# A change to a kernel

A Trainium2 kernel in raw Bass. Each change is traced through the code before it is run; then its result is given, and at the end why.

## The inputs

From the reference program:

~~~python
kernel_name = 'mk_cond_seq_d2_seqx_r8_2ebdb4'
~~~

The reference program's inputs, by name, type and shape:

~~~text
x: float32 [8, 128, 144]
cond_1152: float32 [8, 144]
L0_cond_W_qkv: float32 [144, 432]
L0_cond_b_qkv: float32 [432]
L0_cond_W_proj: float32 [144, 144]
L0_cond_b_proj: float32 [144]
L0_cond_W_fc1: float32 [144, 576]
L0_cond_b_fc1: float32 [576]
L0_cond_W_fc2: float32 [576, 144]
L0_cond_b_fc2: float32 [144]
L0_cond_W_ada: float32 [144, 864]
L0_cond_b_ada: float32 [864]
L1_cond_qkv_w: float32 [144, 432]
L1_cond_qkv_b: float32 [432]
L1_cond_out_w: float32 [144, 144]
L1_cond_out_b: float32 [144]
L1_cond_w1: float32 [144, 576]
L1_cond_b1: float32 [576]
L1_cond_w2: float32 [576, 144]
L1_cond_b2: float32 [144]
L1_cond_ada_w: float32 [144, 864]
L1_cond_ada_b: float32 [864]
~~~

## The kernel

This version passes the check below. Parts that the changes do not touch are left out, as marked.

~~~python
import concourse.bass as bass
from concourse import mybir
from contextlib import ExitStack
def dit_two_blocks(nc, x, cond_t, w_ada, w_qkv, w_proj, w_fc1, w_fc2, marks, out):
    F32 = mybir.dt.float32
    F32R = mybir.dt.float32r
    ALU = mybir.AluOpType
    ACT = mybir.ActivationFunctionType
    AX = mybir.AxisListType
    B, T, C = x.shape
    L = w_qkv.shape[0]
    P = 128
    H = 16
    D = C // H
    R = C - P
    F = w_fc1.shape[2]
    MT = -(-F // P)
    FR = F - (MT - 1) * P
    HP = P // 4
    G = H // 4
    GB = 4
    NG = B // GB
    BANK = 512
    HALF = H * T // 2
    ODD = D + 1
    EPS = 1e-6
    SCALE = 1.0 / 3.0
    ADA = 6 * C
    AC = ADA // 4
    LO_R, HI_R, ONES, LO_A = C, C + R, C + 2 * R, 2 * P
    MAX_HI, MAX_LO = 3 * D, 3 * D + 1
    ctx = ExitStack()
    with ctx:
        def sb(name, shape, dt=F32):
            return ctx.enter_context(nc.sbuf_tensor(name, shape, dt))
        def sem(name):
            return ctx.enter_context(nc.semaphore(name))
        X = sb("X", [P, B, C])
# ... lines 39 to 69 left out
        HS = sb("HS", [P, 2, 3 * P], F32R)
        HT = sb("HT", [P, 3, T], F32R)
        HTM = sb("HTM", [P, NG, 3, GB * T], F32R)
        QK = sb("QK", [P, 3, 2 * (H * HP + 3 * D)], F32R)
        V = sb("V", [P, 4, H * HP])
        KT = sb("KT", [P, 3, G * T], F32R)
# ... lines 76 to 79 left out
        OT = sb("OT", [P, 2 * T])
# ... lines 81 to 86 left out
        GE = sb("GE", [P, NG, MT, GB * T])
        S1 = ctx.enter_context(nc.psum_tensor("S1", [P, 2 * BANK], F32))
        S2 = ctx.enter_context(nc.psum_tensor("S2", [P, 2 * BANK], F32))
        b4, b5, b6, b7 = (ctx.enter_context(nc.psum_tensor(f"bank{i}", [P, BANK], F32)) for i in (4, 5, 6, 7))
        fc1_bank = [S1[:, 0:BANK], S1[:, BANK:], S2[:, 0:BANK], S2[:, BANK:]]
        ada_bank = [fc1_bank[0], b4]
        first_mods_bank = [b6, b7, b4]
        ada_dram = nc.dram_tensor("ada_scratch", (L, HP, ADA), F32, kind="Internal").ap()
        x_in = [sem("x_first_in"), sem("x_second_in"), sem("x_rest_in")]
# ... lines 96 to 118 left out
        silu_e = sem("silu_e")
        silu_done = sem("silu_done")
        ident_ready = sem("ident_ready")
        ada_mm = sem("ada_mm")
        ada_ready = sem("ada_ready")
        masked = sem("masked")
        wq_hi = sem("wq_hi")
        wq_ready = sem("wq_ready")
        w1_hi = sem("w1_hi")
        w1_ready = sem("w1_ready")
        stats_done = sem("stats_done")
        scaled = sem("scaled")
        rstd_done = sem("rstd_done")
        h_ready = sem("h_ready")
        hs_hi = sem("hs_hi")
        hs_lo = sem("hs_lo")
        t1_done = sem("t1_done")
        ht_evac = sem("ht_evac")
        qkv_done = sem("qkv_done")
        split_done = sem("split_done")
        lo_done = sem("lo_done")
        tk_done = sem("tk_done")
        tq_done = sem("tq_done")
        kt_evac = sem("kt_evac")
        q1_evac = sem("q1_evac")
        s1_done = [sem("s1a_done"), sem("s1b_done")]
        max_done = [sem("maxa_done"), sem("maxb_done")]
        nm_done = sem("nm_done")
        t3_done = sem("t3_done")
        q2_evac = sem("q2_evac")
        s2_done = [sem("s2a_done"), sem("s2b_done")]
        exp_done = [sem("expa_done"), sem("expb_done")]
        pv_done = [sem("pva_done"), sem("pvb_done")]
        ot_evac = sem("ot_evac")
        t4_done = sem("t4_done")
        norm_done = sem("norm_done")
        t5_done = sem("t5_done")
        o_evac = sem("o_evac")
        proj_done = sem("proj_done")
        mul_done = sem("mul_done")
        x1_done = sem("x1_done")
# ... lines 160 to 164 left out
        def fc2_bank(l, b):
            return b7 if l == L - 1 and b % 2 else b4
        def ht_bank(q):
            return fc1_bank[3] if q == 1 else b5
        def s1_bank(b, half):
            return S2 if b == 0 and half == 1 else S1
        def heads(ap):
            return ap.rearrange("p (h r) -> p h r", r=HP)
        def plane(n, k):
            return QK[:, n % 3, k * (H * HP + 2 * D):k * (H * HP + 2 * D) + H * HP]
        def both(n, q_at, k_at, columns):
            step = H * HP + 2 * D + k_at - q_at
            pair = QK[:, n % 3, q_at:q_at + 2 * step].rearrange("p (k c) -> p k c", k=2)[:, :, 0:H * HP]
            return pair.rearrange("p k (h r) -> p k h r", r=HP)[:, :, :, 0:columns]
        def by_row(ap):
            return ap.rearrange("p (g j r) -> p j g r", r=HP, g=G)
        FIRST, LAST = -3, B + 1
        def norms(i):
            if i < B - 4:
                return [i + 3]
            return {B - 4: [B - 1, B], B: [i + 4, i + 5], B + 1: [i + 5]}.get(i, [i + 4])
        def split_norms(i):
            return (norms(i), []) if i == B else (norms(i)[0:1], norms(i)[1:])
        FIRST_NORMS = 3
        def k_on_scalar(b):
            return b > GB
        def transposes(i):
            return norms(i - 1) if i > FIRST else []
        block = ctx.enter_context(nc.Block())
        @block.sync
        def _(sp):
            def load(to, frm, s):
                sp.dma_start(to, frm).then_inc(s, 16)
            def load_split(raw, w, l, n, s):
                load(raw[:, 0, 0:n], w[l, 0:P, :], s)
                load(raw[0:w.shape[1] - P, 1, 0:n], w[l, P:, :], s)
            def load_ada(l, half):
                cols = slice(half * 3 * C, (half + 1) * 3 * C)
                load(wada[:, l, 0, cols], w_ada[l, 0:P, cols], wada_in[2 * l + half])
            def store_ada(l):
                sp.wait_ge(ada_ready, l + 1)
                load(ada_dram[l, :, :].rearrange("b (g c) -> g b c", g=4), ada[:, l, :], ada_out[l])
            def load_mods(mod, l, b0, b1, half, s):
                load(mod[:, b0:b1, :],
                     ada_dram[l, b0:b1, half * 3 * C:(half + 1) * 3 * C].partition_broadcast(P), s)
            def load_qkv(l):
                if l > 0:
                    sp.wait_ge(wq_ready, l)
                    sp.wait_ge(wq_rest_ready, 1)
                load_split(raw_q, w_qkv, l, 3 * C, raw_q_in)
            def load_proj(l):
                if l > 0:
                    sp.wait_ge(proj_done, B * l)
                else:
                    sp.wait_ge(wp_cleared, 1)
                load(wp[:, 0, :], w_proj[l, 0:P, :], wp_in)
                load(wp[0:R + 1, 1, :], w_proj[l, P:C + 1, :], wp_in)
            def load_fc1(l):
                if l > 0:
                    sp.wait_ge(w1_ready, l)
                load_split(raw_1, w_fc1, l, F, raw_1_in)
            def load_fc2(l):
                if l > 0:
                    sp.wait_ge(fc2_done, B * l)
                load(w2[:, 0:MT - 1, :], w_fc2[l, 0:(MT - 1) * P, :].rearrange("(m p) c -> p m c", p=P), w2_in)
                load(w2[0:FR + 1, MT - 1, :], w_fc2[l, (MT - 1) * P:F + 1, :], w2_in)
            def load_mod1(l):
                sp.wait_ge(ada_out[l], 16)
                if l > 0:
                    sp.wait_ge(mul_done, B * (l - 1) + GB)
                for k, (b0, b1) in enumerate(((0, 2), (2, 4), (4, B))):
                    if l > 0 and b1 == B:
                        sp.wait_ge(mul_done, B * l)
                    load_mods(MOD1, l, b0, b1, 0, mod1_in[k])
            def load_mod2(l, pair):
                if l > 0 and pair == 0:
                    sp.wait_ge(mul2_done, B * l)
                load_mods(MOD2, l, 2 * pair, 2 * pair + 2, 1, mod2_in[pair])
# ... lines 243 to 261 left out
            for l in range(L):
                for b in range(B):
                    sp.wait_ge(kt_evac, B * l + b + 1)
                    if b == 2:
                        load_fc2(l)
# ... lines 267 to 279 left out
        def _(pool):
            steps, masks = [0], [0]
            def link(ins):
                steps[0] += 1
                ins.then_inc(pool_step, 1)
                pool.wait_ge(pool_step, steps[0])
            def low_weights(l, part, raw, w, n, hi, ready, first=0, end=None):
                pieces = [slice(c, min(c + P, n)) for c in range(0, n, P)][first:end]
                if part == 0:
                    pool.wait_ge(hi, 2 * l + 1)
                    for c in pieces:
                        last = nc.gpsimd.tensor_scalar(split_lo[:, c], split_hi[:, c].bitcast(F32), low_row, 1.0,
                                                       ALU.mult, ALU.mult)
                    last.then_inc(masked, 1)
                elif part == 1:
                    masks[0] += 1
                    pool.wait_ge(masked, masks[0])
                    for c in pieces:
                        nc.gpsimd.tensor_tensor(w[:, 2, c], raw[:, 1, c], split_lo[:, c], ALU.subtract)
                else:
                    pool.wait_ge(hi, 2 * l + 2)
                    for c in pieces:
                        last = nc.gpsimd.tensor_tensor(w[:, 1, c], raw[:, 0, c], w[:, 0, c].bitcast(F32), ALU.subtract)
                    if end is None:
                        last.then_inc(ready, 1)
            def low_weights_first():
                n = 3 * C
                pool.wait_ge(wq_hi, 1)
                for c in range(0, n, C):
                    last = nc.gpsimd.tensor_tensor(wq[:, 1, c:c + C], raw_q[:, 0, c:c + C], wq[:, 0, c:c + C].bitcast(F32),
                                                   ALU.subtract)
                last.then_inc(wq_ready, 1)
            def inv_std(q):
                pool.wait_ge(stats_done, q + 1)
                link(nc.gpsimd.tensor_scalar(veps[:, q % 2:q % 2 + 1], mv[:, q % 2, 1:2], 1.0, EPS, ALU.mult, ALU.add))
                nc.gpsimd.tensor_tensor(rstd[:, q % 2:q % 2 + 1], veps[:, q % 2:q % 2 + 1], mhalf[:],
                                        ALU.pow).then_inc(rstd_done, 1)
            def modulate(q, l, b):
                k = slice(q % 2, q % 2 + 1)
                pool.wait_ge(rstd_done, q + 1)
                link(nc.gpsimd.tensor_scalar(shift0[:, k], mv[:, q % 2, 0:1], rstd[:, k], -1.0, ALU.mult, ALU.mult))
                link(nc.gpsimd.tensor_scalar(h1[:], X[:, b, :], rstd[:, k], shift0[:, k], ALU.mult, ALU.add))
                pool.wait_ge(mod1_in[min(b // 2, 2)], 16 * (l + 1))
                link(nc.gpsimd.tensor_tensor(h2[:], h1[:], MOD1[:, b, C:2 * C], ALU.mult))
                nc.gpsimd.tensor_tensor(hf[:, q % 2, :], h2[:], MOD1[:, b, 0:C], ALU.add).then_inc(h_ready, 1)
            def low_part(q):
                hs, h = HS[:, q % 2, :], hf[:, q % 2, :]
                pool.wait_ge(hs_hi, q + 1)
                nc.gpsimd.tensor_tensor(hs[:, LO_A:LO_A + P], h[:, 0:P], hs[:, 0:P].bitcast(F32), ALU.subtract)
                nc.gpsimd.tensor_tensor(hs[:, LO_R:LO_R + R], h[:, P:C], hs[:, P:C].bitcast(F32), ALU.subtract)
                nc.gpsimd.tensor_copy(hs[:, HI_R:HI_R + R], hs[:, P:C].bitcast(F32)).then_inc(hs_lo, 1)
            def add_residual(n, b):
                pool.wait_ge(mul_done, n + 1)
                nc.gpsimd.tensor_tensor(X[:, b, :], X[:, b, :], tmp[:, n % 2, :], ALU.add).then_inc(x1_done, 1)
            def slot(l, i):
                q0, n = 2 * B * l, B * l + i
                for q in norms(i):
                    inv_std(q0 + q)
                for q in norms(i):
                    if q < B:
                        modulate(q0 + q, l, q)
                for q in norms(i):
                    low_part(q0 + q)
                if 0 <= i - 2 < B:
                    add_residual(n - 2, i - 2)
                if 6 <= i < 9 and l + 1 < L:
                    low_weights(l + 1, i - 6, raw_q, wq, 3 * C, wq_hi, wq_ready)
                if l == 0 and i == 1:
                    low_weights(0, 2, raw_1, w1[:, 0, :, :], MT * P, w1_hi, w1_ready, 0, 3)
                if l == 0 and i == 2:
                    low_weights(0, 2, raw_1, w1[:, 0, :, :], MT * P, w1_hi, w1_ready, 3)
                if l == 0 and i == 3:
                    nc.gpsimd.memset(GE[:, :, MT - 1, :], 1.0).then_inc(pool_cleared, 1)
            nc.gpsimd.memset(mhalf[:], -0.5).then_inc(mhalf_set, 1)
            for l in range(L):
                nc.gpsimd.memset(wada[:, l, 1, :], 0.0).then_inc(wada_cleared, 1)
            link(nc.gpsimd.memset(V[:], 0.0))
            link(nc.gpsimd.memset(o[:], 0.0))
            nc.gpsimd.memset(o[:, C:C + 1], 1.0)
            nc.gpsimd.memset(V[:].rearrange("p a (h r) -> p (a h) r", r=HP)[:, :, D:D + 1], 1.0).then_inc(pool_cleared, 1)
            inv_std(0)
            low_weights_first()
            inv_std(1)
            inv_std(2)
            pool.wait_ge(const_in, 16)
            low_weights(0, 0, raw_1, w1[:, 0, :, :], MT * P, w1_hi, w1_ready)
            low_part(2)
            low_weights(0, 1, raw_1, w1[:, 0, :, :], MT * P, w1_hi, w1_ready)
            slot(0, 0)
            for l in range(L):
                for i in range(1 if l == 0 else 0, LAST + 1):
                    slot(l, i)
                inv_std(2 * B * (l + 1) - 1)
# ... lines 373 to 376 left out
        def _(act):
            def high_weights(part, l, raw, w, n, arrived, hi):
                act.wait_ge(arrived, 32 * (l + 1))
                if part == 0:
                    if hi is w1_hi:
                        act.wait_ge(wq_rest_ready, 1)
                        act.wait_ge(masked, 2 * l)
                    else:
                        act.wait_ge(masked, l)
                    nc.scalar.copy(split_hi[:, 0:n], raw[:, 1, 0:n]).then_inc(hi, 1)
                else:
                    nc.scalar.copy(w[:, 0, 0:n], raw[:, 0, 0:n]).then_inc(hi, 1)
            def high_part(q):
                act.wait_ge(h_ready, q + 1)
                if q >= 2:
                    act.wait_ge(t1_done, q - 1)
                nc.scalar.copy(HS[:, q % 2, 0:C], hf[:, q % 2, :]).then_inc(hs_hi, 1)
            def evac_ht(q, n):
                act.wait_ge(t1_done, q + 1)
                if n > 0:
                    act.wait_ge(qkv_done, n)
                nc.scalar.copy(HT[:].rearrange("p k t -> p (k t)"), ht_bank(q)[:, 0:3 * T]).then_inc(ht_evac, 1)
            def split_qkv(n):
                act.wait_ge(qkv_done, n + 1)
                if n >= 3:
                    act.wait_ge(t3_done, n - 2)
                if n >= 4:
                    act.wait_ge(pv_done[1], n - 3)
                src = b5[:, 0:2 * C].rearrange("p (k h d) -> p k h d", d=D, k=2)
                nc.scalar.copy(both(n, 0, D, 2 * D).rearrange("p k h (s d) -> p k h s d", d=D),
                               src.unsqueeze(3).broadcast_to([P, 2, H, 2, D]))
                nc.scalar.copy(heads(V[:, n % 4, :])[:, :, 0:D],
                               b5[:, 2 * C:3 * C].rearrange("p (h d) -> p h d", d=D)).then_inc(split_done, 1)
            def evac_kt(n):
                act.wait_ge(tk_done, n + 1)
                if n >= 3:
                    act.wait_ge(s2_done[1], n - 2)
                nc.scalar.copy(KT[:, n % 3, :], b6[:]).then_inc(kt_evac, 1)
            def evac_q1(n):
                act.wait_ge(tq_done, n + 1)
                if n >= 2:
                    act.wait_ge(s1_done[1], n - 1)
                nc.scalar.copy(Q1T[:, n % 2, :], b7[:]).then_inc(q1_evac, 1)
            def evac_q2(n):
                act.wait_ge(t3_done, n + 1)
                if n > 0:
                    act.wait_ge(s2_done[1], n)
                nc.scalar.copy(Q2T[:], b6[:]).then_inc(q2_evac, 1)
            def exp_half(n, half):
                act.wait_ge(s2_done[half], n + 1)
                if n > 0:
                    act.wait_ge(pv_done[half], n)
                nc.scalar.activation(Pr[:, half * HALF:(half + 1) * HALF], S2[:], ACT.Exp,
                                     scale=SCALE).then_inc(exp_done[half], 1)
            def evac_ot(n):
                act.wait_ge(pv_done[1], n + 1)
                if n > 0:
                    act.wait_ge(t4_done, n)
                nc.scalar.copy(OT[:], b7[:, 0:2 * T]).then_inc(ot_evac, 1)
            def evac_o(n):
                act.wait_ge(t5_done, n + 1)
                if n > 0:
                    act.wait_ge(proj_done, n)
                nc.scalar.copy(oT[:].rearrange("p k t -> p (k t)"), b4[:, 0:2 * T]).then_inc(o_evac, 1)
            def evac_htm(q, n):
                act.wait_ge(t1_done, q + 1)
                gg, g, c = n // GB, n // GB % NG, n % GB * T
                if gg >= NG:
                    act.wait_ge(fc1_done, MT * (gg - 1))
                nc.scalar.copy(HTM[:, g, :, c:c + T],
                               b5[:, 0:3 * T].rearrange("p (k t) -> p k t", k=3)).then_inc(ht_evac, 1)
            def gelu(gg, g, m):
                act.wait_ge(fc1_done, MT * gg + m + 1)
                if gg >= NG:
                    act.wait_ge(fc2_done, GB * (gg - 1))
                if gg == 0 and m == MT - 1:
                    act.wait_ge(pool_cleared, 2)
                rows = P if m < MT - 1 else FR
                nc.scalar.activation(GE[0:rows, g, m, :], fc1_bank[(MT * g + m) % 4][0:rows, :],
                                     ACT.Gelu_apprx_tanh).then_inc(gelu_done, 1)
            def finish_ada(l):
                act.wait_ge(ada_mm, l + 1)
                nc.scalar.copy(ada[:, l, :], ada_bank[l][:, 0:AC]).then_inc(ada_ready, 1)
            def slot(l, i):
                q0, n0 = 2 * B * l, B * l
                if l == 0 and i == 1:
                    exp_half(n0, 0)
                if 0 <= i + 1 < B and k_on_scalar(i + 1):
                    evac_kt(n0 + i + 1)
                for q in transposes(i)[0:1]:
                    if q < B:
                        evac_ht(q0 + q, n0 + q)
                    else:
                        evac_htm(q0 + q, n0 + q - B)
                if i == LAST:
                    nc.scalar.activation(table[:], mhalf[:], ACT.Gelu_apprx_tanh)
                if 0 <= i + 1 < B:
                    evac_q1(n0 + i + 1)
                if l > 0 and i in (-2, -1):
                    high_weights(i + 2, l, raw_1, w1[:, l, :, :], MT * P, raw_1_in, w1_hi)
                if i in (6, 7) and l + 1 < L:
                    if i == 6:
                        act.wait_ge(qkv_done, n0 + B)
                    high_weights(i - 6, l + 1, raw_q, wq, 3 * C, raw_q_in, wq_hi)
                if 0 <= i - 1 < B and (l > 0 or i > 1):
                    exp_half(n0 + i - 1, 0)
                if 0 <= i + 2 < B:
                    split_qkv(n0 + i + 2)
                if 0 <= i - 2 < B:
                    evac_o(n0 + i - 2)
                for q in split_norms(i)[0]:
                    high_part(q0 + q)
                if l > 0 and i == 0:
                    nc.scalar.activation(table[:], mhalf[:], ACT.Exp)
                if 0 <= i - 1 < B:
                    exp_half(n0 + i - 1, 1)
                if 0 <= i < B:
                    evac_q2(n0 + i)
                for q in transposes(i)[1:]:
                    evac_htm(q0 + q, n0 + q - B)
                if 0 <= i - 1 < B:
                    evac_ot(n0 + i - 1)
                for q in split_norms(i)[1]:
                    high_part(q0 + q)
                if i == LAST:
                    for m in range(3):
                        gelu(NG * l, 0, m)
            nc.scalar.dma_start(cT[:, 0, :], cond_t[0:P, :]).then_inc(cond_in, 16)
            act.wait_ge(cleared, 1)
            nc.scalar.dma_start(cT[0:R, 1, :], cond_t[P:C, :]).then_inc(cond_in, 16)
            act.wait_ge(mhalf_set, 1)
            nc.scalar.activation(table[:], mhalf[:], ACT.Exp)
            nc.scalar.dma_start(consts[:], marks).then_inc(const_in, 16)
            act.wait_ge(cond_in, 32)
            nc.scalar.activation(ce[:], cT[:], ACT.Exp, scale=-1.0).then_inc(silu_e, 1)
            for part in (1, 0):
                high_weights(part, 0, raw_q, wq, 3 * C, raw_q_in, wq_hi)
            act.wait_ge(dve_cleared, 1)
            high_part(0)
            evac_ht(0, 0)
            finish_ada(0)
            high_part(1)
            act.wait_ge(pool_cleared, 1)
            split_qkv(0)
            evac_ht(1, 1)
            high_weights(0, 0, raw_1, w1[:, 0, :, :], MT * P, raw_1_in, w1_hi)
            evac_q1(0)
            high_part(2)
            split_qkv(1)
            high_weights(1, 0, raw_1, w1[:, 0, :, :], MT * P, raw_1_in, w1_hi)
            finish_ada(1)
            evac_kt(1)
            evac_q1(1)
            evac_ht(2, 2)
            evac_q2(0)
            split_qkv(2)
            high_part(3)
            for l in range(L):
                for i in range(1 if l == 0 else 0, LAST + 1):
                    slot(l, i)
                q0, n0 = 2 * B * l + B, B * l
                gelu(NG * l, 0, 3)
                high_part(q0 + B - 1)
                gelu(NG * l, 0, 4)
                evac_htm(q0 + B - 2, n0 + B - 2)
                evac_htm(q0 + B - 1, n0 + B - 1)
                for m in range(MT):
                    gelu(NG * l + 1, 1, m)
# ... lines 545 to 547 left out
        def _(dve):
            steps = [0]
            def link(ins):
                steps[0] += 1
                ins.then_inc(dve_step, 1)
                dve.wait_ge(dve_step, steps[0])
            def norm_stats(q, b):
                if q >= 2:
                    dve.wait_ge(h_ready, q - 1)
                link(nc.vector.bn_stats(bst[:, q % 2, :], X[:, b, :]))
                nc.vector.bn_aggr(mv[:, q % 2, :], bst[:, q % 2, :]).then_inc(stats_done, 1)
            def scale_mlp(q, l, b):
                dve.wait_ge(stats_done, q + 1)
                dve.wait_ge(mod2_in[b // 2], 16 * (l + 1))
                nc.vector.scalar_tensor_tensor(out=h1m[:, q % 2, :], in0=X[:, b, :], scalar=mv[:, q % 2, 0:1],
                                               in1=MOD2[:, b, C:2 * C],
                                               op0=ALU.subtract, op1=ALU.mult).then_inc(scaled, 1)
            def shift_mlp(q, l, b):
                dve.wait_ge(scaled, B * l + b + 1)
                dve.wait_ge(rstd_done, q + 1)
                dve.wait_ge(h_ready, q)
                dve.wait_ge(hs_lo, q - 1)
                nc.vector.scalar_tensor_tensor(out=hf[:, q % 2, :], in0=h1m[:, q % 2, :], scalar=rstd[:, q % 2:q % 2 + 1],
                                               in1=MOD2[:, b, 0:C],
                                               op0=ALU.mult, op1=ALU.add).then_inc(h_ready, 1)
            def scale_first(q):
                k, bank = q % 2, first_mods_bank[q]
                dve.wait_ge(stats_done, q + 1)
                dve.wait_ge(mods_mm, q + 1)
                link(nc.vector.scalar_tensor_tensor(out=h1m[:, k, :], in0=X[:, q, :], scalar=mv[:, k, 0:1],
                                                    in1=bank[:, C:2 * C],
                                                    op0=ALU.subtract, op1=ALU.mult))
# ... lines 580 to 587 left out
            def low_part(q):
                hs, h = HS[:, q % 2, :], hf[:, q % 2, :]
                dve.wait_ge(hs_hi, q + 1)
                dve.wait_ge(hs_lo, q)
                nc.vector.tensor_tensor(hs[:, LO_A:LO_A + P], h[:, 0:P], hs[:, 0:P].bitcast(F32), ALU.subtract)
                nc.vector.tensor_tensor(hs[:, LO_R:LO_R + R], h[:, P:C], hs[:, P:C].bitcast(F32), ALU.subtract)
                nc.vector.tensor_copy(hs[:, HI_R:HI_R + R], hs[:, P:C].bitcast(F32)).then_inc(hs_lo, 1)
            def low_weights_first():
                n = 3 * C
                dve.wait_ge(wq_hi, 2)
                nc.vector.scalar_tensor_tensor(out=wq[:, 2, :], in0=split_hi[:, 0:n].bitcast(F32), scalar=neg_low[:],
                                               in1=raw_q[:, 1, :], op0=ALU.mult, op1=ALU.add).then_inc(wq_rest_ready, 1)
            def low_weights(l, part):
                dve.wait_ge(w1_hi, 2 * l + 1 + part)
                if part == 0:
                    nc.vector.scalar_tensor_tensor(out=w1[:, l, 2, :], in0=split_hi[:].bitcast(F32), scalar=neg_low[:],
                                                   in1=raw_1[:, 1, :], op0=ALU.mult, op1=ALU.add)
                else:
                    nc.vector.tensor_tensor(w1[:, l, 1, :], raw_1[:, 0, :], w1[:, l, 0, :].bitcast(F32),
                                            ALU.subtract).then_inc(w1_ready, 1)
            def low_qk(n):
                dve.wait_ge(split_done, n + 1)
                nc.vector.tensor_tensor(both(n, 2 * D, 0, D),
                                        b5[:, 0:2 * C].rearrange("p (k h d) -> p k h d", d=D, k=2),
                                        both(n, D, D, D).bitcast(F32), ALU.subtract).then_inc(lo_done, 1)
            def evac_kt(n):
                dve.wait_ge(tk_done, n + 1)
                if n >= 3:
                    dve.wait_ge(s2_done[1], n - 2)
                nc.vector.tensor_copy(KT[:, n % 3, :], b6[:]).then_inc(kt_evac, 1)
            def neg_max(b, n, half):
                dve.wait_ge(s1_done[half], n + 1)
                if n >= 2:
                    dve.wait_ge(nm_done, n - 1)
                nc.vector.tensor_reduce(nm[:, n % 2, half * H // 2:(half + 1) * H // 2],
                                        s1_bank(b, half)[:].rearrange("p (h t) -> p h t", t=T), AX.X, ALU.max,
                                        negate=True).then_inc(max_done[half], 1)
            def split_max(n):
                v = by_row(plane(n, 0))
                m = nm[:, n % 2, :].rearrange("p (j g) -> p j g", g=G).unsqueeze(3)
                dve.wait_ge(max_done[1], n + 1)
                link(nc.vector.tensor_copy(v[:, :, :, MAX_HI:MAX_HI + 1], m))
                nc.vector.tensor_tensor(v[:, :, :, MAX_LO:MAX_LO + 1], m, v[:, :, :, MAX_HI:MAX_HI + 1].bitcast(F32),
                                        ALU.subtract).then_inc(nm_done, 1)
            def normalise(n):
                v = b4[:, 0:2 * T].rearrange("p (a r) -> p a r", r=HP)[:, :, 0:2 * ODD].rearrange(
                    "p a (k d) -> p a k d", k=2)
                r = rs[:].rearrange("p (a k) -> p a k", k=2).unsqueeze(3)
                dve.wait_ge(t4_done, n + 1)
                link(nc.vector.reciprocal(r, v[:, :, :, D:D + 1]))
                if n > 0:
                    dve.wait_ge(t5_done, n)
                nc.vector.tensor_tensor(o[:, 0:C].rearrange("p (a k d) -> p a k d", d=D, k=2), v[:, :, :, 0:D],
                                        r.broadcast_to([P, H // 2, 2, D]), ALU.mult).then_inc(norm_done, 1)
            def gate(n, b):
                dve.wait_ge(proj_done, n + 1)
                if n >= 2:
                    dve.wait_ge(x1_done, n - 1)
                nc.vector.tensor_tensor(tmp[:, n % 2, :], b4[:, 2 * T:2 * T + C], MOD1[:, b, 2 * C:3 * C],
                                        ALU.mult).then_inc(mul_done, 1)
            def residual2(l, b):
                n = B * l + b
                dve.wait_ge(fc2_done, n + 1)
                nc.vector.tensor_tensor(tmp2[:, n % 2, :], fc2_bank(l, b)[:, 0:C], MOD2[:, b, 2 * C:3 * C],
                                        ALU.mult).then_inc(mul2_done, 1)
                dve.wait_ge(mul2_done, n + 1)
                nc.vector.tensor_tensor(X[:, b, :], X[:, b, :], tmp2[:, n % 2, :], ALU.add).then_inc(x2_done, 1)
            def stats(l, q):
# ... lines 656 to 658 left out
                elif l == 0:
                    dve.wait_ge(x_in[0 if q == 0 else 1 if q < FIRST_NORMS else 2], 16)
                else:
                    dve.wait_ge(x2_done, n - B + q + 1)
                norm_stats(2 * B * l + q, q % B)
            def slot(l, i):
                q0, n = 2 * B * l, B * l + i
                if l > 0 and i < 0:
                    residual2(l - 1, i + 4)
                if 0 <= i + 1 < B and not k_on_scalar(i + 1) and (l > 0 or i > 1):
                    evac_kt(n + 1)
                if l > 0 and i == 0:
                    neg_max(i, n, 0)
                if l > 0 and i == 1:
                    residual2(l - 1, GB + 2)
                if 0 <= i - 2 < B:
                    normalise(n - 2)
                if 0 <= i < B and (l > 0 or i > 0):
                    neg_max(i, n, 1)
                    if l == 0 and i == 1:
                        evac_kt(n + 1)
                    split_max(n)
                for q in split_norms(i)[0]:
                    if q >= B:
                        scale_mlp(q0 + q, l, q - B)
                        shift_mlp(q0 + q, l, q - B)
                if l > 0 and i == 0:
                    residual2(l - 1, GB)
                if l == 0 and i == 0:
                    neg_max(1, 1, 0)
                if 0 <= i + 2 < B:
                    low_qk(n + 2)
                if 0 <= i and i + 1 < B and (l > 0 or i > 0):
                    neg_max(i + 1, n + 1, 0)
                if l > 0 and i in (0, 1):
                    residual2(l - 1, GB + 2 * i + 1)
                for q in split_norms(i)[1]:
                    scale_mlp(q0 + q, l, q - B)
                    shift_mlp(q0 + q, l, q - B)
                if 0 <= i - 2 < B:
                    gate(n - 2, i - 2)
                for q in norms(i + 1) if i < LAST else [2 * B - 1]:
                    stats(l, q)
                if l > 0 and i in (-2, -1):
                    low_weights(l, i + 2)
# ... lines 704 to 747 left out
            for l in range(L):
# ... lines 749 to 753 left out
                if l + 1 < L:
                    residual2(l, 0)
                    stats(l + 1, 0)
                    for i in range(FIRST, 0):
                        slot(l + 1, i)
                else:
                    for b in range(B):
                        residual2(l, b)
        @block.tensor
        def _(pe):
            def keep_warm(bank, times):
                for _ in range(times):
                    nc.tensor.matmul(bank[:], warm[:], warm[:].unsqueeze(1).broadcast_to([P, BANK // P, P]),
                                     start=True, stop=True)
            def transpose_h(q):
                pe.wait_ge(hs_lo, q + 1)
                for k in range(3):
                    last = nc.tensor.transpose(ht_bank(q)[:, k * T:(k + 1) * T].bitcast(F32R),
                                               HS[:, q % 2, k * P:(k + 1) * P], ident_r[:])
                last.then_inc(t1_done, 1)
            def qkv(l, b, q, n):
                if b == 0:
                    pe.wait_ge(wq_ready, l + 1)
                    pe.wait_ge(wq_rest_ready, 1)
                pe.wait_ge(ht_evac, q + 1)
                pairs = ((0, 0), (0, 1), (1, 2), (2, 0))
                for k, (h, w) in enumerate(pairs):
                    last = nc.tensor.matmul(b5[:, 0:3 * C], HT[:, h, :], wq[:, w, :], start=(k == 0), stop=(k == 3))
                last.then_inc(qkv_done, 1)
            def transpose_k(l, b, n):
                pe.wait_ge(lo_done, n + 1)
                if b >= 2:
                    pe.wait_ge(q2_evac, n - 1)
                if b == 1:
                    pe.wait_ge(kt_evac, n)
                for g in range(G):
                    last = nc.tensor.transpose(b6[:, g * T:(g + 1) * T].bitcast(F32R),
                                               plane(n, 1)[:, g * P:(g + 1) * P], ident_r[:])
                last.then_inc(tk_done, 1)
            def transpose_q(b, n):
                if b >= 3:
                    pe.wait_ge(ot_evac, n - 2)
                elif b > 0:
                    pe.wait_ge(q1_evac, n)
                elif n == 0:
                    pe.wait_ge(h_ready, 2)
                for g in range(G):
                    last = nc.tensor.transpose(b7[:, g * T:(g + 1) * T].bitcast(F32R),
                                               plane(n, 0)[:, g * P:(g + 1) * P], ident_r[:])
                last.then_inc(tq_done, 1)
            def rows_of(half, k, rows=HP):
                return slice(HP * (2 * half + k), HP * (2 * half + k) + rows)
            def max_scores(b, n, half, g):
                for k in range(2):
                    r, c = rows_of(half, k, 3 * D), slice(g * T, (g + 1) * T)
                    last = nc.tensor.matmul(s1_bank(b, half)[:, k * BANK + g * T:k * BANK + (g + 1) * T],
                                            Q1T[r, n % 2, c], KT[r, n % 3, c], start=True, stop=True)
                if g == G - 1:
                    last.then_inc(s1_done[half], 1)
            def exp_scores(n, half, g):
                for k in range(2):
                    r, c = rows_of(half, k), slice(g * T, (g + 1) * T)
                    last = nc.tensor.matmul(S2[:, k * BANK + g * T:k * BANK + (g + 1) * T], KT[r, n % 3, c], Q2T[r, c],
                                            start=True, stop=True)
                if g == G - 1:
                    last.then_inc(s2_done[half], 1)
            def first_scores(n):
                if n == 0:
                    pe.wait_ge(ada_ready, 1)
                else:
                    pe.wait_ge(gelu_done, MT * NG * (n // B))
                    pe.wait_ge(max_done[1], n)
                pe.wait_ge(kt_evac, n + 1)
                pe.wait_ge(q1_evac, n + 1)
                for g in range(G):
                    for half in range(2):
                        max_scores(0, n, half, g)
            def pair_x(i, n):
                if i == 1:
                    pe.wait_ge(max_done[1], n)
                pe.wait_ge(q2_evac, n)
                if n > 1:
                    pe.wait_ge(exp_done[1], n - 1)
                if i < B:
                    pe.wait_ge(max_done[0], n + 1)
                for g in range(G):
                    exp_scores(n - 1, 0, g)
                    if i < B:
                        max_scores(i, n, 1, g)
            def pair_y(i, n):
                if i > 0:
                    pe.wait_ge(exp_done[0], n)
                if i + 1 < B:
                    pe.wait_ge(kt_evac, n + 2)
                    pe.wait_ge(q1_evac, n + 2)
                    pe.wait_ge(max_done[1 if i > 0 else 0], n + 1)
                for g in range(G):
                    if i > 0:
# ... lines 852 to 854 left out
            def transpose_q2(b, n):
                pe.wait_ge(kt_evac, n + 2 if b + 1 < B else n + 1)
                if b >= B - 2:
                    keep_warm(b6, 1)
                pe.wait_ge(nm_done, n + 1)
                for g in range(G):
                    last = nc.tensor.transpose(b6[:, g * T:(g + 1) * T].bitcast(F32R),
                                               plane(n, 0)[:, g * P:(g + 1) * P], ident_r[:])
                last.then_inc(t3_done, 1)
# ... lines 864 to 878 left out
            def transpose_ot(l, b, n):
                pe.wait_ge(ot_evac, n + 1)
                if b > 0:
                    pe.wait_ge(mul_done, n)
                elif l > 0:
                    pe.wait_ge(mul2_done, n)
                else:
                    pe.wait_ge(ada_ready, L)
                for half in range(2):
                    by_half = b4[:, 0:2 * T].rearrange("p (g a r) -> p a g r", a=2, r=HP)
                    last = nc.tensor.transpose(by_half[:, half, :, :], OT[:, half * T:(half + 1) * T], ident)
                last.then_inc(t4_done, 1)
            def transpose_o(n):
                pe.wait_ge(norm_done, n + 1)
                for k in range(2):
                    last = nc.tensor.transpose(b4[:, k * T:(k + 1) * T], o[:, k * P:(k + 1) * P], ident)
                last.then_inc(t5_done, 1)
            def project(l, b, n):
                pe.wait_ge(o_evac, n + 1)
                if b == 0:
                    pe.wait_ge(wp_in, 32 * (l + 1))
                for k in range(2):
                    last = nc.tensor.matmul(b4[:, 2 * T:2 * T + C], oT[:, k, :], wp[:, k, :],
                                            start=(k == 0), stop=(k == 1))
                last.then_inc(proj_done, 1)
            def fc1(l, g, m):
                k = MT * g + m
                if m == 0:
                    pe.wait_ge(ht_evac, 2 * B * l + B + GB * (g + 1))
                    pe.wait_ge(w1_ready, l + 1)
                if k >= 4:
                    pe.wait_ge(gelu_done, MT * NG * l + k - 3)
                elif k == 0:
                    pe.wait_ge(max_done[1], B * (l + 1))
                elif k == 2:
                    pe.wait_ge(exp_done[1], B * (l + 1))
                pairs = ((0, 0), (0, 2), (1, 0), (2, 1))
                for s, (w, h) in enumerate(pairs):
                    last = nc.tensor.matmul(fc1_bank[k % 4], w1[:, l, w, m * P:(m + 1) * P], HTM[:, g, h, :],
                                            start=(s == 0), stop=(s == 3))
                last.then_inc(fc1_done, 1)
            def fc2(l, b, n):
                g = b // GB
                if b == 0:
                    pe.wait_ge(w2_in, 32 * (l + 1))
                    pe.wait_ge(mul_done, n + B)
                elif l < L - 1:
                    pe.wait_ge(mul2_done, n)
                elif b >= 2:
                    pe.wait_ge(mul2_done, n - 1)
                c = (b % GB) * T
                for m in range(MT):
                    if b % GB == 0:
                        pe.wait_ge(gelu_done, MT * (NG * l + g) + m + 1)
                    rows = P if m < MT - 1 else FR + 1
                    last = nc.tensor.matmul(fc2_bank(l, b)[:, 0:C], GE[0:rows, g, m, c:c + T], w2[0:rows, m, :],
                                            start=(m == 0), stop=(m == MT - 1))
                last.then_inc(fc2_done, 1)
            def first_mods(b):
# ... lines 938 to 940 left out
                for k in range(2):
                    last = nc.tensor.matmul(first_mods_bank[b][:, 0:2 * C], cs[:, k, b:b + 1].broadcast_to([P, P]),
                                            wada[:, 0, k, 0:2 * C], start=(k == 0), stop=(k == 1))
                last.then_inc(mods_mm, 1)
            def ada_columns(l):
                for half in range(2):
                    pe.wait_ge(wada_in[2 * l + half], 16)
                pe.wait_ge(wada_rest_in[l], 16)
                for k in range(2):
                    for g in range(4):
                        last = nc.tensor.matmul(ada_bank[l][HP * g:HP * (g + 1), 0:AC], cs[:, k, :],
                                                wada[:, l, k, AC * g:AC * (g + 1)],
                                                start=(k == 0), stop=(k == 1))
                last.then_inc(ada_mm, 1)
            def slot(l, i):
                q0, n = 2 * B * l, B * l + i
                if l == 0 and i == 1:
                    pair_x(i, n)
                if 0 <= i + 1 < B:
                    transpose_k(l, i + 1, n + 1)
                for q in transposes(i)[0:1]:
                    if 1 <= q <= B:
                        pe.wait_ge(lo_done, n - i + q)
                    elif q > 0 or l > 0:
                        pe.wait_ge(ht_evac, q0 + q)
                    transpose_h(q0 + q)
                if 0 <= i + 1 < B:
                    transpose_q(i + 1, n + 1)
                if l > 0 and i in (-2, -1):
                    fc1(l - 1, 1, i + 4)
                if l > 0 and i == 1:
                    fc2(l - 1, GB + 2, n - 1 - B + GB + 2)
                if l > 0 and i == 0:
                    first_scores(n)
                if i <= 0 and 0 <= i + 2 < B:
                    qkv(l, i + 2, q0 + i + 2, n + 2)
                if l > 0 and i == 0:
                    fc2(l - 1, GB, n - B + GB)
                if i == B:
                    pair_x(i, n)
                if i == LAST:
                    fc1(l, 0, 2)
                if 0 <= i - 2 < B:
                    transpose_ot(l, i - 2, n - 2)
                if 0 < i < B and (l > 0 or i > 1):
                    pair_x(i, n)
                if i == B:
                    fc1(l, 0, 0)
                if i > 0 and 0 <= i + 2 < B:
                    qkv(l, i + 2, q0 + i + 2, n + 2)
                if B - 2 <= i < B:
                    pe.wait_ge(ht_evac, q0 + i + 4)
                    keep_warm(b5, 2)
                if 0 <= i - 2 < B:
                    transpose_o(n - 2)
                if 0 <= i <= B:
                    pair_y(i, n)
                if 0 <= i < B:
                    transpose_q2(i, n)
                if l > 0 and i in (0, 1):
                    fc2(l - 1, GB + 2 * i + 1, n - i - B + GB + 2 * i + 1)
                if i >= B:
                    fc1(l, 0, 1 if i == B else 3)
                if 0 <= i - 2 < B:
                    project(l, i - 2, n - 2)
                for q in transposes(i)[1:]:
                    pe.wait_ge(lo_done, n - i + B)
                    pe.wait_ge(ht_evac, q0 + q)
                    transpose_h(q0 + q)
                if 0 <= i - 1 < B:
                    for half in range(2):
                        values(i - 1, n - 1, half)
            pe.wait_ge(warm_ready, 1)
            spare = fc1_bank[2]
            keep_warm(spare, 8)
            pe.wait_ge(silu_done, 1)
            first_mods(0)
            first_mods(1)
            keep_warm(spare, 3)
            pe.wait_ge(ident_ready, 1)
            transpose_h(0)
            ada_columns(0)
            qkv(0, 0, 0, 0)
            first_mods(2)
            transpose_h(1)
            keep_warm(spare, 2)
            transpose_k(0, 0, 0)
            transpose_q(0, 0)
            pe.wait_ge(lo_done, 1)
            qkv(0, 1, 1, 1)
            first_scores(0)
            pe.wait_ge(h_ready, 3)
            ada_columns(1)
            keep_warm(b6, 3)
            transpose_k(0, 1, 1)
            transpose_q(1, 1)
            pe.wait_ge(lo_done, 2)
            transpose_h(2)
            pe.wait_ge(kt_evac, 2)
            keep_warm(b6, 2)
            transpose_q2(0, 0)
            pair_y(0, 0)
            qkv(0, 2, 2, 2)
            pe.wait_ge(ada_ready, L)
            keep_warm(b4, 3)
            for l in range(L):
                for i in range(1 if l == 0 else 0, LAST + 1):
                    slot(l, i)
                q0, n0 = 2 * B * l, B * l
                pe.wait_ge(ht_evac, q0 + 2 * B - 2)
                transpose_h(q0 + 2 * B - 2)
                fc1(l, 0, 4)
                fc2(l, 0, n0)
                pe.wait_ge(ht_evac, q0 + 2 * B - 1)
                transpose_h(q0 + 2 * B - 1)
                fc2(l, 1, n0 + 1)
                fc1(l, 1, 0)
                fc2(l, 2, n0 + 2)
                fc1(l, 1, 1)
                if l + 1 < L:
                    slot(l + 1, -2)
                    fc2(l, 3, n0 + 3)
                    slot(l + 1, -1)
                    fc1(l, 1, 4)
                else:
                    fc2(l, 3, n0 + 3)
                    for m in range(2, MT):
                        fc1(l, 1, m)
            for b in range(GB, B):
                fc2(L - 1, b, B * (L - 1) + b)
def kernel(**inputs):
    import numpy as np
# ... lines 1073 to 1075 left out
    def by_layer(names, rows):
        return np.stack([np.concatenate(rows(np.asarray(inputs[w]), np.asarray(inputs[b])[None, :])) for w, b in names])
    def plain(w, b):
        return [w, b]
    def stacked(w, b):
        return [w, w[128:], w[128:], b, b]
    x = np.ascontiguousarray(inputs["x"])
    channels = x.shape[2]
# ... lines 1084 to 1086 left out
    def with_ones(w, b):
        return [w, b, ones]
    rest = x.shape[2] - 128
    marks = np.zeros((128, 129), np.float32)
# ... lines 1091 to 1104 left out
    aps = {k: nc.dram_tensor(f"in_{k}", a.shape, mb.dt.from_np(a.dtype), kind="ExternalInput").ap()
           for k, a in arrays.items()}
    out = nc.dram_tensor("out_x", x.shape, mb.dt.from_np(x.dtype), kind="ExternalOutput").ap()
    dit_two_blocks(nc, *aps.values(), out)
    r = run(nc, [{f"in_{k}": a for k, a in arrays.items()}], core_ids=[0])
    return r.results[0]["out_x"]
~~~

## The check

Each version is built for the chip and then run in the instruction-level simulator with its race detector on. The run must end, and the outputs must be finite and agree with the reference within bounds. A version can fail by a data race, a semaphore race, a deadlock, NaN or inf, wrong values, a read of memory that it has not written, or a refusal by the build. The simulator fills memory that was never written with NaN and refuses most reads of bytes that still belong to an earlier tile.

## Change 1, to the kernel above

~~~diff
--- before.py
+++ after.py
@@ -136,6 +136,7 @@
         ht_evac = sem("ht_evac")
         qkv_done = sem("qkv_done")
         split_done = sem("split_done")
+        cast_done = sem("cast_done")
         lo_done = sem("lo_done")
         tk_done = sem("tk_done")
         tq_done = sem("tq_done")
@@ -185,9 +186,11 @@
             return {B - 4: [B - 1, B], B: [i + 4, i + 5], B + 1: [i + 5]}.get(i, [i + 4])
         def split_norms(i):
             return (norms(i), []) if i == B else (norms(i)[0:1], norms(i)[1:])
+        def late_transposes(i):
+            return transposes(i) if B - 2 <= i < B else []
         FIRST_NORMS = 3
         def k_on_scalar(b):
-            return b > GB
+            return GB < b < B - 1
         def transposes(i):
             return norms(i - 1) if i > FIRST else []
         block = ctx.enter_context(nc.Block())
@@ -335,7 +338,6 @@
                 q0, n = 2 * B * l, B * l + i
                 for q in norms(i):
                     inv_std(q0 + q)
-                for q in norms(i):
                     if q < B:
                         modulate(q0 + q, l, q)
                 for q in norms(i):
@@ -348,7 +350,7 @@
                     low_weights(0, 2, raw_1, w1[:, 0, :, :], MT * P, w1_hi, w1_ready, 0, 3)
                 if l == 0 and i == 2:
                     low_weights(0, 2, raw_1, w1[:, 0, :, :], MT * P, w1_hi, w1_ready, 3)
-                if l == 0 and i == 3:
+                if l == 0 and i == 5:
                     nc.gpsimd.memset(GE[:, :, MT - 1, :], 1.0).then_inc(pool_cleared, 1)
             nc.gpsimd.memset(mhalf[:], -0.5).then_inc(mhalf_set, 1)
             for l in range(L):
@@ -398,13 +400,17 @@
                 nc.scalar.copy(HT[:].rearrange("p k t -> p (k t)"), ht_bank(q)[:, 0:3 * T]).then_inc(ht_evac, 1)
             def split_qkv(n):
                 act.wait_ge(qkv_done, n + 1)
+                cast_qk(n)
+                copy_v(n)
+            def cast_qk(n):
                 if n >= 3:
                     act.wait_ge(t3_done, n - 2)
                 if n >= 4:
                     act.wait_ge(pv_done[1], n - 3)
                 src = b5[:, 0:2 * C].rearrange("p (k h d) -> p k h d", d=D, k=2)
                 nc.scalar.copy(both(n, 0, D, 2 * D).rearrange("p k h (s d) -> p k h s d", d=D),
-                               src.unsqueeze(3).broadcast_to([P, 2, H, 2, D]))
+                               src.unsqueeze(3).broadcast_to([P, 2, H, 2, D])).then_inc(cast_done, 1)
+            def copy_v(n):
                 nc.scalar.copy(heads(V[:, n % 4, :])[:, :, 0:D],
                                b5[:, 2 * C:3 * C].rearrange("p (h d) -> p h d", d=D)).then_inc(split_done, 1)
             def evac_kt(n):
@@ -463,7 +469,7 @@
                     exp_half(n0, 0)
                 if 0 <= i + 1 < B and k_on_scalar(i + 1):
                     evac_kt(n0 + i + 1)
-                for q in transposes(i)[0:1]:
+                for q in transposes(i)[0:1] if not late_transposes(i) else []:
                     if q < B:
                         evac_ht(q0 + q, n0 + q)
                     else:
@@ -480,23 +486,29 @@
                     high_weights(i - 6, l + 1, raw_q, wq, 3 * C, raw_q_in, wq_hi)
                 if 0 <= i - 1 < B and (l > 0 or i > 1):
                     exp_half(n0 + i - 1, 0)
+                for q in late_transposes(i):
+                    evac_htm(q0 + q, n0 + q - B)
                 if 0 <= i + 2 < B:
                     split_qkv(n0 + i + 2)
                 if 0 <= i - 2 < B:
                     evac_o(n0 + i - 2)
-                for q in split_norms(i)[0]:
-                    high_part(q0 + q)
+                if i < B - 4:
+                    for q in norms(i):
+                        high_part(q0 + q)
                 if l > 0 and i == 0:
                     nc.scalar.activation(table[:], mhalf[:], ACT.Exp)
                 if 0 <= i - 1 < B:
                     exp_half(n0 + i - 1, 1)
+                if i == B - 4 or i >= B - 1:
+                    for q in split_norms(i)[0]:
+                        high_part(q0 + q)
                 if 0 <= i < B:
                     evac_q2(n0 + i)
                 for q in transposes(i)[1:]:
                     evac_htm(q0 + q, n0 + q - B)
                 if 0 <= i - 1 < B:
                     evac_ot(n0 + i - 1)
-                for q in split_norms(i)[1]:
+                for q in split_norms(i)[1] if i == B - 4 else norms(i) if B - 4 < i < B - 1 else []:
                     high_part(q0 + q)
                 if i == LAST:
                     for m in range(3):
@@ -517,8 +529,10 @@
             finish_ada(0)
             high_part(1)
             act.wait_ge(pool_cleared, 1)
-            split_qkv(0)
+            act.wait_ge(qkv_done, 1)
+            cast_qk(0)
             evac_ht(1, 1)
+            copy_v(0)
             high_weights(0, 0, raw_1, w1[:, 0, :, :], MT * P, raw_1_in, w1_hi)
             evac_q1(0)
             high_part(2)
@@ -606,7 +620,7 @@
                     nc.vector.tensor_tensor(w1[:, l, 1, :], raw_1[:, 0, :], w1[:, l, 0, :].bitcast(F32),
                                             ALU.subtract).then_inc(w1_ready, 1)
             def low_qk(n):
-                dve.wait_ge(split_done, n + 1)
+                dve.wait_ge(cast_done if n == 0 else split_done, n + 1)
                 nc.vector.tensor_tensor(both(n, 2 * D, 0, D),
                                         b5[:, 0:2 * C].rearrange("p (k h d) -> p k h d", d=D, k=2),
                                         both(n, D, D, D).bitcast(F32), ALU.subtract).then_inc(lo_done, 1)
@@ -958,7 +972,7 @@
                     pair_x(i, n)
                 if 0 <= i + 1 < B:
                     transpose_k(l, i + 1, n + 1)
-                for q in transposes(i)[0:1]:
+                for q in transposes(i)[0:1] if not late_transposes(i) else []:
                     if 1 <= q <= B:
                         pe.wait_ge(lo_done, n - i + q)
                     elif q > 0 or l > 0:
@@ -978,19 +992,22 @@
                     fc2(l - 1, GB, n - B + GB)
                 if i == B:
                     pair_x(i, n)
+                if 0 <= i - 2 < B:
+                    transpose_ot(l, i - 2, n - 2)
                 if i == LAST:
                     fc1(l, 0, 2)
-                if 0 <= i - 2 < B:
-                    transpose_ot(l, i - 2, n - 2)
                 if 0 < i < B and (l > 0 or i > 1):
                     pair_x(i, n)
                 if i == B:
                     fc1(l, 0, 0)
                 if i > 0 and 0 <= i + 2 < B:
                     qkv(l, i + 2, q0 + i + 2, n + 2)
+                for q in late_transposes(i):
+                    pe.wait_ge(ht_evac, q0 + q)
+                    transpose_h(q0 + q)
                 if B - 2 <= i < B:
-                    pe.wait_ge(ht_evac, q0 + i + 4)
-                    keep_warm(b5, 2)
+                    pe.wait_ge(kt_evac, min(n + 2, n - i + B))
+                    keep_warm(b6, 2)
                 if 0 <= i - 2 < B:
                     transpose_o(n - 2)
                 if 0 <= i <= B:
@@ -1027,6 +1044,7 @@
             transpose_k(0, 0, 0)
             transpose_q(0, 0)
             pe.wait_ge(lo_done, 1)
+            pe.wait_ge(split_done, 1)
             qkv(0, 1, 1, 1)
             first_scores(0)
             pe.wait_ge(h_ready, 3)
@@ -1047,9 +1065,9 @@
                 for i in range(1 if l == 0 else 0, LAST + 1):
                     slot(l, i)
                 q0, n0 = 2 * B * l, B * l
+                fc1(l, 0, 4)
                 pe.wait_ge(ht_evac, q0 + 2 * B - 2)
                 transpose_h(q0 + 2 * B - 2)
-                fc1(l, 0, 4)
                 fc2(l, 0, n0)
                 pe.wait_ge(ht_evac, q0 + 2 * B - 1)
                 transpose_h(q0 + 2 * B - 1)
~~~

### Trace

1. Hunks in order, with B=8, GB=4, NG=2, L=2, MT=5, D=9, C=144 (from the indices, `SCALE = 1/3` and H=16).
 - New semaphore `cast_done`.
 - `late_transposes(i)`: `norms` gives transposes(6)=[9] and transposes(7)=[10]. `k_on_scalar` is now true for 5 and 6 only, so evac_kt(7) moves to DVE.
 - Pool: inv_std and modulate share one loop. The GE memset moves from slot 3 to slot 5 (`pool_cleared`).
 - ACT: split_qkv becomes cast_qk plus copy_v (b5, QK, V).
 - ACT slots: evac_htm(9) and (10) move, and high_part placement changes (HS, hf).
 - ACT prologue: evac_ht(1,1) goes between cast_qk(0) and copy_v(0). low_qk(0) waits on `cast_done`.
 - PE: late transposes move after pair_x. transpose_ot goes ahead of fc1(l,0,2). Warm-up moves from b5 to b6 behind `kt_evac`.
 - PE: qkv(0,1) also waits on `split_done` 1. fc1(l,0,4) goes ahead of transpose_h(14).
 Partly left out: first_mods, pair_y, shift_first, stats, values, kernel, and the DVE prologue.

2. Names and operands. `late_transposes` calls `transposes`, defined a few lines later but before any call. The chained conditional iterators parse. evac_kt(7) on DVE is the existing tensor_copy from PSUM b6 into KT, already used for smaller b. No storage is added, only one semaphore.

3. Pool merge. It matters only where norms has several entries.
 - Slot 4, [7,8]: inv_std(7), modulate(7), inv_std(8), then low_part(7) and low_part(8). modulate(7) waits `rstd_done` 8, which inv_std(7) gives. inv_std(8) writes rstd column 0, last read by modulate(6) in slot 3.
 - stats(8) waits `h_ready` 7, and modulate(6) supplies it. shift_mlp(8) waits `h_ready` 8 and `rstd_done` 9. No cycle.
 - Slot 8, [12,13]: neither is modulated, so the order stays as it was.

4. GE memset. The consumer `gelu(gg=0, m=4)` does `act.wait_ge(pool_cleared, 2)` after LAST. Pool slot 5 needs nothing from gelu. Every write to GE plane 4 follows that wait in the ACT queue, so the move holds.

5. KT on DVE for b=7, slot 6.
 - transpose_k(7) waits `lo_done` n0+8 (DVE slot 5) and `q2_evac` n0+6 (ACT slot 5), so b6 is free.
 - DVE evac_kt(7) waits `tk_done` n0+8 and `s2_done[1]` n0+5, which covers exp_scores(n0+4), the previous user of that KT slot.
 - Could the `kt_evac` increments from ACT (6) and DVE (7) come unordered? evac_kt(6) precedes evac_q2(5) on ACT, whose FIFO the Trainium skill's PSUM page states. transpose_k(7) waits that evac_q2, and evac_kt(7) waits transpose_k(7). Ordered.
 - evac_kt(7) is first in DVE slot 6; before it stands stats(10), which needs x1 of batch 2 from Pool slot 4. pair_y(6), by its printed waits, wants `kt_evac` n0+8. No loop.

6. b6 warm-up. Slot 6 waits `kt_evac` min(n0+8, n0+8): evac_kt(7) has read b6. In slot 7 the wait is again n0+8, which does not cover ACT's evac_q2(6) reading b6. Is that a race? pair_x(7), earlier in the same PE slot, does `pe.wait_ge(q2_evac, n)` with n=n0+7, which is evac_q2(6). Covered. transpose_q2 overwrites the bank afterwards.

7. Late transposes and b5.
 - Slot 6: transpose_h(9) waits `ht_evac` q0+9 (evac_htm(8)) and `hs_lo` q0+10. low_qk(7), the last other reader of b5, was waited on by transpose_k(7) at the top of slot 6.
 - ACT evac_htm(9) stands after exp_half(5,0), which needs only pair_x(6), ahead of the late transpose on PE.
 - Slot 7: transpose_h(10) waits evac_htm(9), and slot 8's transpose_h(11) waits evac_htm(10). The removed b5 warm-up leaves no reader behind.

8. high_part placement. i<4 is unchanged. In slot 4, high_part(7) comes after exp_half(3,1) and high_part(8) at the end. Slots 5 and 6 put 9 and 10 at the end; slots 7, 8 and 9 put 11, then 12 and 13, then 14 after exp_half(.,1). Each q appears once.
 - Slot 6 cycle check: shift_mlp(10) on DVE needs `rstd_done` 11, hence Pool slot 5 finished, hence high_part(9) at ACT slot 5 end, hence evac_ot(4) and PE values(4) in slot 5. On the printed lines PE slot 5 asks DVE for nothing later than slot 5 work. No cycle.
 - Slot 7: high_part(11) needs shift_mlp(11), which follows neg_max(7,.,1) and split_max; those need pair_x(7) and not evac_q2(7). No cycle.
 - Slot 8: high_part(13) needs `t1_done` 12, transpose_h(11) at the top of PE slot 8. Available.
 - HS reuse stays behind `t1_done` q-1.

9. Tail. fc1(l,0,4) waits gelu 0, after evac_htm(13) in ACT slot 9, whose transpose_h(13) is in PE slot 9. gelu(0,4) then precedes evac_htm(14), and transpose_h(14) follows fc1(4) on PE; both engines agree. transpose_ot(7) before fc1(l,0,2) needs evac_ot(7) from ACT slot 8. Both orders complete.

10. Prologue. ACT: cast_qk(0), evac_ht(1,1), copy_v(0).
 - Deadlock? evac_ht(1,1) waits `t1_done` 2. transpose_h(1) precedes transpose_k(0) on PE and needs `hs_lo` 2, from DVE's low_part(1), which waits for high_part(1), already issued. low_qk(0) needs only `cast_done` 1, given before evac_ht, so whichever way DVE's unseen prologue orders low_part(1) and low_qk(0), neither waits on copy_v(0).
 - Overwrite of b5? qkv(0,1) waits both `lo_done` 1 and the new `split_done` 1, so both readers have finished. QK writes are disjoint: cast takes q columns 0..2D and k columns D..3D, low_qk the remaining D of each.

11. The one pair left unordered: DVE low_qk(0) reads b5[:, 0:288] and ACT copy_v(0) reads b5[:, 288:432]. Before, `split_done` put copy_v first. The PSUM page says reads by two engines of one bank and quadrant at once can collide on silicon, disjoint columns included.
 - Both accesses are reads of disjoint bytes, so there is no conflicting write for an ordinary race.
 - In time, ACT has evac_ht (384 columns, roughly 460 ns by the skill's cycle table) and its `t1_done` wait before copy_v, while low_qk takes about 425 ns from `cast_done`. Overlap looks unlikely but nothing rules it out. Whether the checker rejects such a read pair is not shown.

12. Weighing. No deadlock, stale value or write race is found on the printed lines. The riskiest new access is the b5 pair of step 11: its overwrite is closed by `pe.wait_ge(split_done, 1)`, and its read against read stays open as a possible bank conflict. A pass is the likelier forecast, with a bank conflict as the alternative.

Verdict before the run: it passes the check (chance of passing: 69 in 100).

### Result

The version failed with a data race.

~~~text
PsumBankConflict: PSUM bank conflict (core 0): Activation READ(bank5) and the earlier DVE READ(bank5) both use PSUM bank 5, partitions 0-31, and nothing orders them: the earlier instruction is DVE instruction #39 and engine Activation is only synchronized with DVE instructions through #38.
Prior Instruction I-1292 : DVE TensorTensor wait:S[cast_done]>=1 out=[dt.float32r@QK_set+18:[[3234, 128], [32, 32], [1, 9]]] in=[dt.float32@bank5_set:[[512, 128], [1, 288]], dt.float32@QK_set+9:[[3234, 128], [530, 2], [32, 16], [1, 9]]] op=AluOpType.subtract  update:S[lo_done]++1
Current Instruction I-613 : ACT TensorCopy out=[dt.float32@V_set:[[2048, 128], [32, 16], [1, 9]]] in=[dt.float32@bank5_set+288:[[512, 128], [1, 144]]]  update:S[split_done]++1
~~~

## Trying a fix

Step 11 names it: DVE #39, `low_qk(0)` released by `cast_done`, and ACT I-613, `copy_v(0)`, both read bank 5; ACT is synchronized only through #38. `copy_v(0)` must wait for `lo_done`; later `low_qk` calls already wait `split_done`, and the early DVE start survives.

~~~diff
--- before.py
+++ after.py
@@ -533,4 +533,5 @@
             cast_qk(0)
             evac_ht(1, 1)
+            act.wait_ge(lo_done, 1)
             copy_v(0)
             high_weights(0, 0, raw_1, w1[:, 0, :, :], MT * P, raw_1_in, w1_hi)
~~~

The first `lo_done` increment comes from `low_qk(0)` itself, so the wait orders #39 before `copy_v(0)`; later increments follow it on DVE. The new risk is a deadlock, but `low_qk(0)` asks only for `cast_done`, given earlier, and ACT already depended on everything through #38. `qkv(0, 1)` keeps both waits. A fault hidden later, in the moved transposes or warm-up, is the remaining doubt; a pass is much likelier. Chance of passing: 87 in 100.

The patched version passed the check.

The run confirms that the one wait closes the reported pair and that no further fault stood behind it in the check; the patched version was not run on a chip. The DVE prologue that calls `low_qk(0)` is left out, so that nothing else there blocks it rests on the message's #38 and on the passed run. The patch cures the fault. It gives up only the overlap of `copy_v(0)` with `low_qk(0)`: ACT and what follows on its queue wait for that subtraction, while the early start on `cast_done` and the rest of the change stay.

## Why change 1 failed

The deciding rule is in the message and in the Trainium skill's PSUM page: two engines must not use one bank and 32-partition quadrant at once, two reads and disjoint columns included. In the kernel before the change `low_qk(0)` waited for `split_done`, which the second copy of `split_qkv(0)` raised, so the reads were ordered.

On silicon, two such reads that overlap in time can raise `PSUM_COLLISION` and return wrong data. Whether these two overlap was not tried on a chip.

The trace in hindsight. Step 11 found the exact pair and cited the PSUM rule, then let it go: "Overlap looks unlikely but nothing rules it out. Whether the checker rejects such a read pair is not shown." The message shows that the detector judges ordering ("nothing orders them"), not estimated durations; the step itself called this "The one pair left unordered". "Both accesses are reads of disjoint bytes, so there is no conflicting write for an ordinary race" is true of the bytes, but it does not clear a PSUM pair, where the skill page counts reads against reads.

Step 12 then weighed a missing order as the lesser chance and forecast a pass, which was false. The timing figures in step 11 (about 460 ns and 425 ns) are estimates; not run.

Step 7 says that `exp_half(5,0)` "needs only pair_x(6)"; the printed `exp_half` also does `act.wait_ge(pv_done[half], n)`. That slip has no part in the failure.

To carry over. When a consumer's wait is moved from the last of two PSUM reads on one engine to the first, check that the second read is ordered against any other engine's access to the same bank and quadrant, even for disjoint columns, and do not excuse a missing order by estimated timing.
